# A change to a kernel

A Trainium2 kernel in raw Bass. Each change is traced through the code before it is run; then its result is given, and at the end why.

## The inputs

From the reference program:

~~~python
kernel_name = 'mk_vit_tower_d2_tok_img512_r4_5cd7cf'
~~~

The reference program's inputs, by name, type and shape:

~~~text
x: float32 [16, 1, 128, 128]
L0_tok_W1_w: float32 [128, 256]
L0_tok_W1_b: float32 [128]
L0_tok_W1_sw: float32 [128, 256]
L0_tok_W1_sb: float32 [128]
L0_tok_W2_w: float32 [128, 256]
L0_tok_W2_b: float32 [128]
L0_tok_W2_sw: float32 [128, 256]
L0_tok_W2_sb: float32 [128]
L0_tok_W3_w: float32 [128, 128]
L0_tok_W3_b: float32 [128]
L0_tok_eps_in1: float32 [256]
L0_tok_eps_out1: float32 [128]
L0_tok_eps_in2: float32 [256]
L0_tok_eps_out2: float32 [128]
L0_attn_qkv: float32 [128, 3, 8, 64]
L0_attn_q_bias: float32 [8, 64]
L0_attn_positional: float32 [64, 8, 64]
L0_attn_out_w: float32 [512, 128]
L0_attn_out_b: float32 [128]
L0_ffn_Wg: float32 [128, 8]
L0_ffn_bg: float32 [8]
L0_ffn_W1: float32 [8, 128, 512]
L0_ffn_b1: float32 [8, 512]
L0_ffn_W2: float32 [8, 512, 128]
L0_ffn_b2: float32 [8, 128]
L1_ffn_Wg: float32 [128, 8]
L1_ffn_W1: float32 [8, 128, 256]
L1_ffn_b1: float32 [8, 256]
L1_ffn_W2: float32 [8, 256, 128]
L1_ffn_b2: float32 [8, 128]
~~~

## The kernel

This version passes the check below. Parts that the changes do not touch are left out, as marked.

~~~python
import numpy as np
import concourse.bass as bass
from concourse import mybir
from contextlib import ExitStack
F32 = mybir.dt.float32
F32R = mybir.dt.float32r
BF16 = mybir.dt.bfloat16
ALU = mybir.AluOpType
ACT = mybir.ActivationFunctionType
AX = mybir.AxisListType
P = 128
B, L, X = 16, 64, 128
TOK = B * L
NT = TOK // P
HALF = TOK // 2
TH = NT // 2
KT = 2
HEADS, HD = 8, 64
NP = HEADS // 2
FREQS = 64
E0, F0 = 8, 512
FT = F0 // P
E1, F1 = 8, 256
CAP = L * 2 // E1
SLOT = 2 * CAP
EPS = 1e-5
MASKED = -1000.0 * HD ** 0.5
NREL = 4
NS = NREL + 2
EO, EI, EOC, BIAS = 0, 256, 260, 262
W3, B3, OB, QB, WO, BG, WG0, WG1 = 0, 128, 256, 384, 388, 900, 908, 916
SMALL = 924
IDENT, PE_, SINS, REV, SLOTS, CONSTS = 0, 128, 256, 320, 328, 360
RAW0 = F0 + FT * X
RAW1 = F1 + 2 * X + 2 + 1
def qkv_bank(n):
    return (0, 1, 2, 3, 5, 6)[n % 6] if n < 12 else (4, 5, 6, 7, 2, 3)[n % 6]
def tower(nc, x_cols, tok_w, tok_eps, qkv_w, pos_w, small, consts, moe0, moe0_b1, moe0_b2, moe1, rel_dram, comb_dram, out):
    names = ["dve_step", "in_tok_w0", "in_tok_w1", "in_eps", "in_x0", "in_x1", "in_small", "in_consts", "in_qkv", "in_pos", "in_moe1",
             "idle_made", "table", "pads_made", "pads_out", "block_zeros", "half_made", "zeros_made",
             "eps_abs", "eps_sqrt", "eps_sign", "eps_root", "noise_outer", "noisy_w", "noisy_b", "pe_bias", "out_bias",
             "gate_full", "inner_full", "gate", "gate_cap", "gate_exp", "gate_log", "gate_sum", "gate_sigmoid",
             "gated_inner", "mixed", "embed_full", "h_ready",
             "ln_stats", "ln_moments", "ln_eps", "ln_rstd", "ln_out",
             "turned", "xt_hi", "xt_lo", "qkv_w_hi", "qkv_w_lo",
             "qkv_full", "q_even", "q_odd", "k_ready", "v_ready", "v_ready_act", "emb_full", "emb_ready",
             "scores_full", "pos_ready", "qk_ready", "rel_added", "row_max", "shifted", "probs", "prob_sum",
             "prob_rsum", "normed", "probs_turned", "probs_t", "heads_full", "heads_t", "mixed_full", "h1_ready",
             "gate_w_hi", "gate_w_lo", "router_full", "router", "combT_full", "combT", "comb_out",
             "w_hi", "w_lo", "p1_full", "silu", "h_hi", "h_lo", "y_full", "y_scaled", "acc", "acc_start",
             "h1_turned", "acc_turned", "h2_ready",
             "x4t", "self_full", "self_max", "self_shift", "self_probs", "self_sum", "self_rsum",
             "self_turned", "self_pt", "self_y", "h3_ready",
             "choice_full", "choice", "choice_turned", "choice_t", "top8", "taken", "top", "slots_turned", "onehot", "gated",
             "gather_full", "xg_hi", "xg_lo", "xn_hi", "xn_lo", "u1_hi", "u1_lo", "e1_full", "gelu", "e1_y_full", "e1_y", "c_turned", "c_ready",
             "y_turned", "y_ready0", "y_ready1", "h4_full", "h4_ready", "out_done"]
    with ExitStack() as ctx:
        S = {n: ctx.enter_context(nc.semaphore(n)) for n in names}
        for n in range(NREL):
            for kind in ("rel_out", "rel_in"):
                S[kind, n] = ctx.enter_context(nc.semaphore(f"{kind}{n}"))
        for n in range(2):
            for kind in ("in_raw", "in_b1", "in_b2", "in_comb"):
                S[kind, n] = ctx.enter_context(nc.semaphore(f"{kind}{n}"))
        def sb(where, name, *shape, dt=F32):
            return where.enter_context(nc.sbuf_tensor(name, [P, *shape], dt))
        banks = ctx.enter_context(nc.psum_tensor("banks", [P, 8, 512], F32))
        bank = [banks[:, n] for n in range(8)]
        cst = sb(ctx, "cst", CONSTS)
        sml = sb(ctx, "sml", SMALL)
        eps = sb(ctx, "eps", BIAS + 4)
        eps_f = sb(ctx, "eps_f", 3, EOC + 2)
        pe_b3 = sb(ctx, "pe_b3", X)
        h_a = sb(ctx, "h_a", NT, X)
        h_b = sb(ctx, "h_b", NT, X)
        xn = sb(ctx, "xn", NT, X)
        xt_hi = sb(ctx, "xt_hi", TOK, dt=F32R)
        xt_lo = sb(ctx, "xt_lo", TOK, dt=F32R)
        stats = sb(ctx, "stats", 4, NT, 6)
        mv = sb(ctx, "mv", 4, NT, 2)
        var_eps = sb(ctx, "var_eps", 4, NT)
        rstd = sb(ctx, "rstd", 4, NT)
        mhalf = sb(ctx, "mhalf", NT)
        raw = [sb(ctx, f"raw{j}", RAW0) for j in range(2)]
        b1 = [sb(ctx, f"b1_{j}", FT) for j in range(2)]
        b2s = [sb(ctx, f"b2s{j}", 1) for j in range(2)]
        w_hi = [sb(ctx, f"w_hi{j}", 2 * F0, dt=F32R) for j in range(2)]
        w_lo = [sb(ctx, f"w_lo{j}", 2 * F0, dt=F32R) for j in range(2)]
        wg_hi = sb(ctx, "wg_hi", E0, dt=F32R)
        wg_lo = sb(ctx, "wg_lo", E0, dt=F32R)
        m1 = sb(ctx, "m1", E1, RAW1)
        idle = sb(ctx, "idle", 512, dt=BF16)
        spare = sb(ctx, "spare", 4)
        s_prob = sb(ctx, "s_prob", NT, P)
        ident = cst[:, IDENT:IDENT + P]
        with ExitStack() as tok:
            x_in = sb(tok, "x_in", 2, KT, HALF)
            tw = sb(tok, "tw", 4, KT, P)
            outer = sb(tok, "outer", 2, KT, P)
            wn = sb(tok, "wn", 2, KT, P)
            bn = sb(tok, "bn", 2)
            gate = sb(tok, "gate", 2, HALF)
            u = sb(tok, "u", 2, HALF)
            softplus = sb(tok, "softplus", 2, HALF)
            inner = sb(tok, "inner", 2, HALF)
            mixed = sb(tok, "mixed", 2, HALF)
        with ExitStack() as att:
            k_emb = sb(att, "k_emb", NP, B + 1, L)
            v_sb = sb(att, "v_sb", NT, HEADS * HD)
# ... lines 110 to 112 left out
            q_block = sb(att, "q_block", NP, B, 2, L)
            qw_hi = sb(att, "qw_hi", 3 * HEADS * HD, dt=F32R)
            qw_lo = sb(att, "qw_lo", 3 * HEADS * HD, dt=F32R)
            qw = sb(att, "qw", 3 * HEADS * HD)
            pw = sb(att, "pw", HEADS * HD)
            pos_sb = sb(att, "pos_sb", NREL, 2, L, NP)
# ... lines 119 to 152 left out
        def read_rel(sp, t):
            n, k = t % NREL, t // NREL
            sp.wait_ge(S["rel_out", n], 16 * (k + 1))
            if k:
                sp.wait_ge(S["rel_added"], t - NREL + 1)
            for n2 in range(2):
                sp.dma_start(rel_sb[n2 * L:(n2 + 1) * L, n].rearrange("p b c n -> p b (c n)"),
                             bass.AP(tensor=rel_dram.tensor, offset=n * P * 1024 + n2 * L * 1024 + (L - 1) * NP,
                                     ap=[[1024 - NP, L], [512, 2], [1, 256]])).then_inc(S["rel_in", n], 16)
        @block.sync
        def _(sp):
# ... lines 164 to 169 left out
            sp.dma_start(pw[0:FREQS], pos_w).then_inc(S["in_pos"], 16)
            sp.dma_start(qw[:], qkv_w).then_inc(S["in_qkv"], 16)
            sp.dma_start(sml[:], small).then_inc(S["in_small"], 16)
            for e in range(2):
# ... lines 174 to 182 left out
            def write_rel(t):
                n, k = t % NREL, t // NREL
                sp.wait_ge(S["pos_ready"], t + 1)
                if k:
                    sp.wait_ge(S["rel_in", n], 32 * k)
                sp.dma_start(bass.AP(tensor=rel_dram.tensor, offset=n * P * 1024, ap=[[1024, P], [512, 2], [1, 256]]),
                             pos_sb[:, n].rearrange("p b c n -> p b (c n)")).then_inc(S["rel_out", n], 16)
# ... lines 190 to 220 left out
                sp.wait_ge(S["h4_ready"], c + 1)
                sp.dma_start(out_v[:, c * TH:(c + 1) * TH], h_a[:, c * TH:(c + 1) * TH]).then_inc(S["out_done"], 16)
            sp.wait_ge(S["out_done"], 32)
        @block.gpsimd
        def _(pool):
            pool.memset(mhalf[:], -0.5).then_inc(S["half_made"], 1)
            def rstd_of(k, c):
                cols = slice(c * TH, (c + 1) * TH)
                n = 2 * k + c
                pool.wait_ge(S["ln_moments"], TH * (n + 1))
                pool.tensor_scalar(var_eps[:, k, cols], mv[:, k, cols, 1], EPS, None, ALU.add).then_inc(S["ln_eps"], 1)
                pool.wait_ge(S["ln_eps"], n + 1)
                pool.tensor_tensor(rstd[:, k, cols], var_eps[:, k, cols], mhalf[:, cols], ALU.pow).then_inc(S["ln_rstd"], 1)
            pool.wait_ge(S["half_made"], 1)
            for n2 in range(2):
                rows = slice(n2 * L, (n2 + 1) * L)
                if n2:
                    pool.wait_ge(S["block_zeros"], 1)
                pool.memset(q_block[rows, :, :, 1 - n2, :].rearrange("p n b i -> p (n b) i"), 0.0).then_inc(S["block_zeros"], 1)
            pool.wait_ge(S["block_zeros"], 2)
            pool.wait_ge(S["in_consts"], 16)
            pool.wait_ge(S["in_small"], 16)
            pool.tensor_tensor(pe_b3[:], cst[:, PE_:PE_ + X], sml[:, B3:B3 + X], ALU.add).then_inc(S["pe_bias"], 1)
            pool.wait_ge(S["qkv_w_hi"], 1)
            pool.tensor_tensor(qw_lo[:], qw[:], qw_hi[:].bitcast(F32), ALU.subtract).then_inc(S["qkv_w_lo"], 1)
            pool.memset(s_prob[:], 0.0).then_inc(S["zeros_made"], 1)
            for c in range(2):
                rstd_of(0, c)
            pool.wait_ge(S["h_ready"], 2)
            for t in range(NT):
                pool.tensor_tensor(h_b[:, t], h_a[:, t], sml[:, OB:OB + X], ALU.add).then_inc(S["out_bias"], 1)
            def low_weights(e, j):
                pool.wait_ge(S["w_hi"], e + 1)
                pool.tensor_tensor(w_lo[j][:], raw[j][:], w_hi[j][:].bitcast(F32), ALU.subtract)\
                    .then_inc(S["w_lo"], 1)
            for e in range(2):
                low_weights(e, e)
            for t in range(NT):
                a = score[:, t % NS].rearrange("p n b j -> p (n b) j")
                if t == 6:
                    rstd_of(1, 0)
                pool.wait_ge(S["prob_rsum"], t + 1)
                pool.tensor_tensor(a, a, srow[:, 2, t].unsqueeze(2).broadcast_to([P, 8, L]), ALU.mult)\
                    .then_inc(S["normed"], 1)
            rstd_of(1, 1)
            def accumulate(e, c):
                pool.wait_ge(S["y_scaled"], 2 + 2 * e + c + 1)
                pool.wait_ge(S["acc"], 2 + 2 * e + c)
                pool.tensor_tensor(acc[:, c], acc[:, c], scaled[:, c], ALU.add).then_inc(S["acc"], 1)
            pool.wait_ge(S["acc_start"], 2)
            pool.nop().then_inc(S["acc"], 2)
            with pool.Fori(0, 3) as i:
                for j in (1, 0):
                    low_weights(2 * i + (3 - j), 1 - j)
                    for c in range(2):
                        accumulate(2 * i + (1 - j), c)
            for c in range(2):
                accumulate(6, c)
            accumulate(7, 0)
            for c in range(2):
                rstd_of(2, c)
            pool.wait_ge(S["u1_hi"], 1)
            pool.tensor_tensor(u1_lo[:], m1[:, :, 0:F1], u1_hi[:].bitcast(F32), ALU.subtract).then_inc(S["u1_lo"], 1)
            for c in range(2):
                rstd_of(3, c)
            for c in range(2):
                tiles = slice(c * TH, (c + 1) * TH)
                pool.wait_ge(S["xn_hi"], c + 1)
                pool.tensor_tensor(xn_lo[:, tiles], xn[:, tiles], xn_hi[:, tiles].bitcast(F32), ALU.subtract)\
                    .then_inc(S["xn_lo"], 1)
            for g in range(4):
                pool.wait_ge(S["onehot"], g + 1)
                pool.tensor_tensor(gated[:, 2 * g:2 * g + 2].rearrange("p t e s -> p (t e) s"),
                                   onehot[:, 2 * g:2 * g + 2].rearrange("p t e s -> p (t e) s").bitcast(F32),
                                   choice[:, 2, 2 * g:2 * g + 2].rearrange("p t e -> p (t e)").unsqueeze(2)
                                   .broadcast_to([P, 2 * E1, SLOT]), ALU.mult).then_inc(S["gated"], 1)
        @block.scalar
        def _(act):
            act.wait_ge(S["eps_abs"], 1)
            act.activation(eps_f[:, 2], eps_f[:, 0], ACT.Sqrt).then_inc(S["eps_sqrt"], 1)
            act.wait_ge(S["in_eps"], 16)
            act.activation(eps_f[:, 1], eps[:, 0:BIAS], ACT.Sign).then_inc(S["eps_sign"], 1)
            for c in range(2):
                act.wait_ge(S["gate_cap"], c + 1)
                act.activation(u[:, c], u[:, c], ACT.Exp).then_inc(S["gate_exp"], 1)
            for c in range(2):
                act.wait_ge(S["gate_exp"], c + 1)
                act.activation(softplus[:, c], u[:, c], ACT.Ln, bias=1.0, scale=0.5).then_inc(S["gate_log"], 1)
            for c in range(2):
                act.wait_ge(S["gate_sum"], c + 1)
                act.activation(u[:, c], softplus[:, c], ACT.Sigmoid).then_inc(S["gate_sigmoid"], 1)
            def turned_hi(n, b, cols):
                act.wait_ge(S["turned"], n + 1)
                act.activation(xt_hi[:, cols], bank[b][:], ACT.Copy).then_inc(S["xt_hi"], 1)
            def copy_qk(c):
                for np_ in range(NP):
                    n = 12 * c + np_
                    act.wait_ge(S["qkv_full"], n + 1)
                    act.activation(q_block[0:L, np_, c * 8:(c + 1) * 8, 0, :],
                                   bank[qkv_bank(n)][0:L].rearrange("p (b i) -> p b i", b=8), ACT.Identity,
                                   bias=sml[0:L, QB + np_:QB + np_ + 1]).then_inc(S["q_even"], 1)
                if c:
                    copy_scores(2)
                for np_ in range(NP):
                    n = 12 * c + NP + np_
                    act.wait_ge(S["qkv_full"], n + 1)
                    act.activation(k_emb[:, np_, c * 8:(c + 1) * 8].rearrange("p b i -> p (b i)"), bank[qkv_bank(n)][:], ACT.Copy)\
                        .then_inc(S["k_ready"], 1)
            def copy_scores(t):
                both = banks[:, 2 * (t % 2):2 * (t % 2) + 2].rearrange("p h (m s j) -> p (h m) s j", m=4, s=2)
                act.wait_ge(S["scores_full"], t + 1)
                if t >= NREL:
                    act.wait_ge(S["rel_out", t % NREL], 16 * (t // NREL))
                act.activation(pos_sb[:, t % NREL].rearrange("p b c n -> p n b c"),
                               both[:, :, 1].rearrange("p (n b) c -> p n b c", n=NP), ACT.Copy).then_inc(S["pos_ready"], 1)
                if t >= NS:
                    act.wait_ge(S["probs_turned"], t - NS + 1)
                act.activation(score[:, t % NS].rearrange("p n b j -> p (n b) j"), both[:, :, 0], ACT.Copy)\
                    .then_inc(S["qk_ready"], 1)
            def exps(t):
                act.wait_ge(S["shifted"], t + 1)
                a = score[:, t % NS].rearrange("p n b j -> p (n b j)")
                act.activation(a, a, ACT.Exp, scale=HD ** -0.5).then_inc(S["probs"], 1)
            for c in range(2):
                act.wait_ge(S["ln_stats"], (c + 1) * TH)
                act.activation(h_a[:, c * TH:(c + 1) * TH].rearrange("p t x -> p (t x)"), bank[5 + c][:], ACT.Copy)\
                    .then_inc(S["h_ready"], 1)
            turned_hi(0, 7, slice(0, HALF))
            copy_qk(0)
            act.wait_ge(S["in_small"], 16)
            act.activation(wg_hi[:], sml[:, WG0:WG0 + E0], ACT.Copy).then_inc(S["gate_w_hi"], 1)
            for e in range(2):
                act.wait_ge(S["in_raw", e], 16)
                act.activation(w_hi[e][:], raw[e][:], ACT.Copy).then_inc(S["w_hi"], 1)
            turned_hi(1, 4, slice(HALF, TOK))
            for t in range(2):
                copy_scores(t)
            copy_qk(1)
            exps(0)
            copy_scores(3)
            for t in range(2):
                act.wait_ge(S["qkv_full"], 12 + 2 * NP + t + 1)
                act.activation(v_sb[:, TH + t], bank[qkv_bank(12 + 2 * NP + t)][:], ACT.Copy).then_inc(S["v_ready_act"], 1)
            for t in range(NT + 1):
                if t >= 1:
                    act.wait_ge(S["probs_turned"], t)
                    if t >= 3:
                        act.wait_ge(S["heads_full"], t - 2)
                    act.activation(probs_t[:, (t - 1) % 2].rearrange("p n j -> p (n j)"), bank[4][:], ACT.Copy)\
                        .then_inc(S["probs_t"], 1)
                if t == NT - 1:
                    act.activation(spare[:, 2:3], mhalf[:, 0:1], ACT.Silu).then_inc(S["table"], 1)
                if t + 1 < NT:
                    exps(t + 1)
                if t + NREL < NT:
                    copy_scores(t + NREL)
                if t == NT:
                    turned_hi(2, 2, slice(0, HALF))
                if t >= 1:
                    act.wait_ge(S["heads_full"], t)
                    if t >= 3:
                        act.wait_ge(S["mixed_full"], t - 2)
                    for b2 in range(2):
                        act.activation(heads_t[:, (t - 1) % 2, :, b2 * L:(b2 + 1) * L],
                                       bank[5 + b2][:, 0:NP * L].rearrange("p (n i) -> p n i", n=NP), ACT.Copy)\
                            .then_inc(S["heads_t"], 1)
            def silus(e, c, j, first=False):
                if c == 0:
                    act.wait_ge(S["in_b1", j], 8 * (e - j) + 16)
                for ft in range(FT):
                    n = 8 * e + 4 * c + ft
                    act.wait_ge(S["p1_full"], n + 1)
                    if not first:
                        act.wait_ge(S["h_lo"], n - 3)
                    act.activation(hid[:, ft], bank[ft][:], ACT.Silu, bias=b1[j][:, ft:ft + 1]).then_inc(S["silu"], 1)
            def high_weights(e, j):
                act.wait_ge(S["in_raw", j], 8 * (e - j) + 16)
                act.wait_ge(S["y_full"], 2 * e)
                act.activation(w_hi[j][:], raw[j][:], ACT.Copy).then_inc(S["w_hi"], 1)
            act.wait_ge(S["mixed_full"], NT)
            silus(0, 0, 0, first=True)
            turned_hi(3, 7, slice(HALF, TOK))
            for c in range(2):
                act.wait_ge(S["h1_turned"], c + 1)
                act.activation(acc[:, c], bank[5 + c][:], ACT.Copy).then_inc(S["acc_start"], 1)
            silus(0, 1, 0)
            act.wait_ge(S["router"], 1)
            act.activation(rt[:, 9, 0:NT], rt[:, 8, 0:NT], ACT.Tanh, scale=0.5).then_inc(S["router"], 1)
            act.wait_ge(S["combT_full"], 1)
            act.activation(comb_t[0:NT * E0], bank[5][0:NT * E0, 0:P], ACT.Copy).then_inc(S["combT"], 1)
            silus(1, 0, 1)
            with act.Fori(0, 3) as i:
                for j in (1, 0):
                    high_weights(2 * i + (3 - j), 1 - j)
                    silus(2 * i + (2 - j), 1, j)
                    silus(2 * i + (3 - j), 0, 1 - j)
            silus(7, 1, 1)
            act.wait_ge(S["half_made"], 1)
            act.activation(spare[:, 0:1], mhalf[:, 0:1], ACT.Exp).then_inc(S["table"], 1)
            act.wait_ge(S["in_moe1"], 16)
            act.activation(u1_hi[:], m1[:, :, 0:F1], ACT.Copy).then_inc(S["u1_hi"], 1)
            def copy_turned(n, b, c):
                act.wait_ge(S["turned"], n + 1)
                act.activation(x4t[:, c * TH:(c + 1) * TH].rearrange("p t j -> p (t j)"), bank[b][:], ACT.Copy)\
                    .then_inc(S["x4t"], 1)
            for c in range(2):
                act.wait_ge(S["ln_stats"], 2 * NT + (c + 1) * TH)
                act.activation(h_a[:, c * TH:(c + 1) * TH].rearrange("p t x -> p (t x)"), bank[4 + c][:], ACT.Copy)\
                    .then_inc(S["h2_ready"], 1)
            for c in range(2):
                copy_turned(4 + c, 6 + c, c)
            act.wait_ge(S["zeros_made"], 1)
            for c in range(2):
                tiles = slice(c * TH, (c + 1) * TH)
                act.wait_ge(S["self_shift"], c + 1)
                for b2 in range(2):
                    rows = slice(b2 * L, (b2 + 1) * L)
                    act.activation(s_prob[rows, tiles, b2 * L:(b2 + 1) * L], s_shift[rows, tiles], ACT.Exp)\
                        .then_inc(S["self_probs"], 1)
            for c in range(2):
                act.wait_ge(S["self_turned"], c + 1)
                act.activation(s_pt[:, c * TH:(c + 1) * TH].rearrange("p t j -> p (t j)"), bank[2 + c][:], ACT.Copy)\
                    .then_inc(S["self_pt"], 1)
            for c in range(2):
                copy_turned(6 + c, c, c)
            def high_tokens(c):
                tiles = slice(c * TH, (c + 1) * TH)
                act.wait_ge(S["ln_out"], 3 * NT + (c + 1) * TH)
                act.activation(xn_hi[:, tiles], xn[:, tiles], ACT.Copy).then_inc(S["xn_hi"], 1)
            high_tokens(0)
            act.wait_ge(S["choice"], 1)
            act.activation(choice[:, 1], choice[:, 0], ACT.Exp).then_inc(S["choice"], 1)
            high_tokens(1)
            act.wait_ge(S["choice_turned"], 1)
            act.activation(st[0:NT * E1, 0], bank[3][0:NT * E1, 0:P], ACT.Copy).then_inc(S["choice_t"], 1)
            act.activation(spare[:, 1:2], mhalf[:, 0:1], ACT.Gelu).then_inc(S["table"], 1)
            for g in range(4):
                act.wait_ge(S["gather_full"], g + 1)
                act.activation(xg_hi[:, :, 2 * g:2 * g + 2].rearrange("p e t s -> p t e s"),
                               bank[4 + g][:].rearrange("p (t e s) -> p t e s", t=2, e=E1), ACT.Copy)\
                    .then_inc(S["xg_hi"], 1)
            def copy_y(eg):
                act.wait_ge(S["y_turned"], 2 * eg + 1)
                act.activation(y_nat[:, 0:TH, eg], bank[6][:].rearrange("p (t x) -> p t x", t=TH), ACT.Copy)\
                    .then_inc(S["y_ready0"], 1)
            for e in range(E1):
                act.wait_ge(S["e1_full"], e + 1)
                if e >= 2:
                    act.wait_ge(S["e1_y_full"], e - 1)
                for ft in range(2):
                    act.activation(hmid[:, e % 2, ft], bank[e % 2][:, ft * NT * SLOT:(ft + 1) * NT * SLOT], ACT.Gelu,
                                   bias=m1[:, e, RAW1 - 3 + ft:RAW1 - 2 + ft]).then_inc(S["gelu"], 1)
                if e == 5:
                    copy_y(0)
            copy_y(1)
        @block.tensor
        def _(pe):
            mm = pe.matmul
            def three(out_, l_hi, l_lo, r_hi, r_lo, start=True, stop=True):
                mm(out_, l_hi, r_hi, start=start, stop=False)
                mm(out_, l_hi, r_lo, start=False, stop=False)
                return mm(out_, l_lo, r_hi, start=False, stop=stop)
            def turn(k, c, b, src):
                for t in range(TH):
                    pe.wait_ge(S["ln_out"], (2 * k + c) * TH + t + 1)
                    last = pe.transpose(bank[b][:, t * P:(t + 1) * P], src[:, c * TH + t], ident)
                last.then_inc(S["turned"], 1)
            def keep_busy(n, b):
                for _ in range(n):
                    mm(bank[b][:], idle[:, 0:P], idle[:], start=True, stop=True)
            pe.wait_ge(S["idle_made"], 1)
            keep_busy(10, 7)
            for layer, full in ((0, "gate_full"), (1, "inner_full")):
                pe.wait_ge(S["noisy_w"], layer + 1)
                for c in range(2):
                    pe.wait_ge(S["in_x0"] if c == 0 else S["in_x1"], 16)
                    for kt in range(KT):
                        last = mm(bank[2 * c + layer][:], wn[:, layer, kt], x_in[:, c, kt], start=kt == 0, stop=kt == KT - 1)
                    last.then_inc(S[full], 1)
            pe.wait_ge(S["in_pos"], 16)
# ... lines 501 to 517 left out
            def project(c):
# ... lines 519 to 521 left out
                for m in range(12):
                    n = 12 * c + m
                    qkv_bank_free(n)
                    if m < 8:
                        w = slice(m * P, (m + 1) * P)
                        last = three(bank[qkv_bank(n)][:], qw_hi[:, w], qw_lo[:, w], xt_hi[:, cols], xt_lo[:, cols])
                    else:
                        x_ = slice(c * HALF + (m - 8) * P, c * HALF + (m - 7) * P)
                        w = slice(8 * P, 12 * P)
                        last = three(bank[qkv_bank(n)][:], xt_hi[:, x_], xt_lo[:, x_], qw_hi[:, w], qw_lo[:, w])
                    last.then_inc(S["qkv_full"], 1)
                    if c and m in (3, 7):
# ... lines 534 to 552 left out
            def wait_item(n):
                c, m = n // 12, n % 12
                if m < 4:
                    pe.wait_ge(S["q_even"], 4 * c + m + 1)
                    pe.wait_ge(S["q_odd"], 4 * c + m + 1)
                elif m < 8:
                    pe.wait_ge(S["k_ready"], 4 * c + m - 3)
                elif c and m < 10:
                    pe.wait_ge(S["v_ready_act"], m - 7)
                else:
                    pe.wait_ge(S["v_ready"], 4 * c + m - 7 - 2 * c)
# ... lines 564 to 653 left out
            def down(e, c, j, first=False):
                if first:
                    pe.wait_ge(S["acc_start"], 2)
                pe.wait_ge(S["y_scaled"], 2 * e + c + 1)
                for ft in range(FT):
                    pe.wait_ge(S["h_lo"], 8 * e + 4 * c + ft + 1)
                    w = slice(F0 + ft * X, F0 + (ft + 1) * X)
                    last = three(bank[6 + c][:], w_hi[j][:, w], w_lo[j][:, w], hid_hi[:, c, ft], hid_lo[:, c, ft],
                                 start=ft == 0, stop=ft == FT - 1)
                last.then_inc(S["y_full"], 1)
            pe.nop().then_inc(S["y_full"], 2)
            up(0, 0, 0, first=True, parts=(1, 2, 3))
            def turn_h1(c):
                pe.wait_ge(S["h1_ready"], (c + 1) * TH)
                pe.wait_ge(S["heads_t"], 2 * NT)
                for t in range(TH):
                    last = pe.transpose(bank[5 + c][:, t * P:(t + 1) * P], h_b[:, c * TH + t], ident)
                last.then_inc(S["h1_turned"], 1)
# ... lines 672 to 701 left out
            def tile_of(src, t):
                return src[:, t // TH, t % TH * P:(t % TH + 1) * P]
# ... lines 704 to 715 left out
            def self_scores(c):
                pe.wait_ge(S["x4t"], c + 1)
                for t in range(c * TH, (c + 1) * TH):
                    for b2 in range(2):
                        img = slice((2 * t + b2) * L, (2 * t + b2 + 1) * L)
                        o = t % TH * L
                        last = mm(bank[c][b2 * L:(b2 + 1) * L, o:o + L], x4f[:, img], x4f[:, img], start=True, stop=True)
                last.then_inc(S["self_full"], 1)
# ... lines 724 to 742 left out
            def choose(c):
                pe.wait_ge(S["x4t"], 2 + c + 1)
                for t in range(c * TH, (c + 1) * TH):
                    last = mm(bank[2][:, t * E1:(t + 1) * E1], x4t[:, t], sml[:, WG1:WG1 + E1], start=True, stop=True)
                return last
# ... lines 748 to 768 left out
            def turn_gates(g):
                pe.wait_ge(S["gated"], g + 1)
                pe.wait_ge(S["onehot"], 4)
                if g >= 2:
                    pe.wait_ge(S["c_ready"], g - 1)
                for k in range(4):
                    t, eg = 2 * g + k // 2, k % 2
                    last = pe.transpose(bank[2 + g % 2][:, k * P:(k + 1) * P],
                                        gated[:, t, eg * 4:(eg + 1) * 4].rearrange("p e s -> p (e s)"), ident)
                last.then_inc(S["c_turned"], 1)
            def up1(e):
                if e >= 2:
                    pe.wait_ge(S["gelu"], 2 * e - 2)
                for ft in range(2):
                    w = slice(ft * P, (ft + 1) * P)
                    last = three(bank[e % 2][:, ft * NT * SLOT:(ft + 1) * NT * SLOT], u1_hi[:, e, w], u1_lo[:, e, w],
                                 xg_hi[:, e].rearrange("p t s -> p (t s)"), xg_lo[:, e].rearrange("p t s -> p (t s)"))
                last.then_inc(S["e1_full"], 1)
            def down1(e):
                pe.wait_ge(S["gelu"], 2 * e + 2)
                if e >= 2:
                    pe.wait_ge(S["e1_y"], e - 1)
                for ft in range(2):
                    last = mm(bank[4 + e % 2][:, 0:NT * SLOT], m1[:, e, F1 + ft * X:F1 + (ft + 1) * X],
                              hmid[:, e % 2, ft], start=ft == 0, stop=ft == 1)
                last.then_inc(S["e1_y_full"], 1)
            def turn_y(eg):
                pe.wait_ge(S["e1_y"], 4 * (eg + 1))
                for c in range(2):
                    if eg:
                        pe.wait_ge(S["y_ready0"] if c == 0 else S["y_ready1"], 1)
                    for t in range(TH):
                        last = pe.transpose(bank[6 + c][:, t * P:(t + 1) * P],
                                            y_g[:, c * TH + t, eg * 4:(eg + 1) * 4].rearrange("p e s -> p (e s)"), ident)
                    last.then_inc(S["y_turned"], 1)
            def combine(eg, c):
                pe.wait_ge(S["y_ready0"] if c == 0 else S["y_ready1"], eg + 1)
                pe.wait_ge(S["c_ready"], 4)
                for t in range(TH):
                    tt = c * TH + t
                    last = mm(bank[2 + c][:, t * P:(t + 1) * P], c_mat[:, tt, eg], y_nat[:, tt, eg],
                              start=eg == 0 and t == 0, stop=eg == 1 and t == TH - 1)
                return last
            turn_gates(0)
            turn_gates(1)
            pe.wait_ge(S["u1_lo"], 1)
            pe.wait_ge(S["xg_lo"], 4)
            up1(0)
            for e in range(E1):
                if e + 1 < E1:
                    up1(e + 1)
                if e < 2:
                    turn_gates(2 + e)
                down1(e)
                if e == 4:
                    turn_y(0)
                if e in (5, 6):
                    combine(0, e - 5)
            keep_busy(2, 0)
            turn_y(1)
            for c in range(2):
                combine(1, c).then_inc(S["h4_full"], 1)
        @block.vector
        def _(dve):
            steps = [0]
            def link(ins):
                steps[0] += 1
                ins.then_inc(S["dve_step"], 1)
                dve.wait_ge(S["dve_step"], steps[0])
            dve.memset(idle[:], 0.0).then_inc(S["idle_made"], 1)
            dve.memset(pads[:], MASKED).then_inc(S["pads_made"], 1)
            dve.wait_ge(S["in_eps"], 16)
            dve.scalar_tensor_tensor(out=eps_f[:, 0], in0=eps[:, 0:BIAS], scalar=-1.0, in1=eps[:, 0:BIAS], op0=ALU.mult, op1=ALU.max)\
               .then_inc(S["eps_abs"], 1)
            dve.wait_ge(S["eps_sign"], 1)
            dve.wait_ge(S["eps_sqrt"], 1)
            dve.tensor_tensor(eps_f[:, 0], eps_f[:, 1], eps_f[:, 2], ALU.mult).then_inc(S["eps_root"], 1)
            dve.wait_ge(S["eps_root"], 1)
            for layer in range(2):
                dve.wait_ge(S["in_tok_w0"] if layer == 0 else S["in_tok_w1"], 16)
                for kt in range(KT):
                    ei = EI + 2 * layer + kt
                    dve.scalar_tensor_tensor(out=outer[:, layer, kt], in0=tw[:, 2 * layer + 1, kt],
                                             scalar=eps_f[:, 0, ei:ei + 1], in1=eps_f[:, 0, layer * P:(layer + 1) * P],
                                             op0=ALU.mult, op1=ALU.mult).then_inc(S["noise_outer"], 1)
                b = BIAS + 2 * layer
                dve.scalar_tensor_tensor(out=bn[:, layer:layer + 1], in0=eps[:, b + 1:b + 2],
                                         scalar=eps_f[:, 0, EOC + layer:EOC + layer + 1], in1=eps[:, b:b + 1],
                                         op0=ALU.mult, op1=ALU.add).then_inc(S["noisy_b"], 1)
                dve.wait_ge(S["noise_outer"], 2 * layer + 2)
                dve.tensor_tensor(wn[:, layer], tw[:, 2 * layer], outer[:, layer], ALU.add).then_inc(S["noisy_w"], 1)
            for c in range(2):
                dve.wait_ge(S["noisy_b"], 1)
                dve.wait_ge(S["gate_full"], c + 1)
                dve.tensor_scalar(gate[:, c], bank[2 * c][:], bn[:, 0:1], None, ALU.add).then_inc(S["gate"], 1)
                dve.wait_ge(S["gate"], c + 1)
                dve.tensor_scalar(u[:, c], gate[:, c], 40.0, None, ALU.min).then_inc(S["gate_cap"], 1)
            dve.wait_ge(S["noisy_b"], 2)
            for c in range(2):
                dve.wait_ge(S["inner_full"], c + 1)
                dve.scalar_tensor_tensor(out=inner[:, c], in0=bank[2 * c + 1][:], scalar=bn[:, 1:2], in1=gate[:, c],
                                         op0=ALU.add, op1=ALU.mult).then_inc(S["gated_inner"], 1)
            dve.wait_ge(S["in_qkv"], 16)
            dve.tensor_copy(qw_hi[:], qw[:]).then_inc(S["qkv_w_hi"], 1)
            for c in range(2):
                dve.wait_ge(S["gate_log"], c + 1)
                dve.tensor_tensor(softplus[:, c], softplus[:, c], gate[:, c], ALU.add).then_inc(S["gate_sum"], 1)
            dve.wait_ge(S["noisy_w"], 2)
            dve.wait_ge(S["gate_sum"], 2)
            dve.wait_ge(S["emb_full"], 1)
            dve.tensor_copy(k_emb[:, :, B], bank[4][:, 0:NP * L].rearrange("p (n v) -> p n v", n=NP)).then_inc(S["emb_ready"], 1)
            for c in range(2):
                dve.wait_ge(S["gate_sigmoid"], c + 1)
                dve.wait_ge(S["gated_inner"], c + 1)
                dve.tensor_tensor(mixed[:, c], inner[:, c], u[:, c], ALU.mult).then_inc(S["mixed"], 1)
            def norm_stats(k, src, t):
                dve.bn_stats(stats[:, k, t], src[:, t]).then_inc(S["ln_stats"], 1)
            def norm_moment(k, t):
                dve.wait_ge(S["ln_stats"], k * NT + t + 1)
                dve.bn_aggr(mv[:, k, t], stats[:, k, t]).then_inc(S["ln_moments"], 1)
            def norm_moments(k, c):
                for t in range(c * TH, (c + 1) * TH):
                    norm_moment(k, t)
            def norm_apply(k, c, src):
                dve.wait_ge(S["ln_rstd"], 2 * k + c + 1)
                for t in range(c * TH, (c + 1) * TH):
                    dve.tensor_scalar(xn[:, t], src[:, t], mv[:, k, t, 0:1], rstd[:, k, t:t + 1], ALU.subtract, ALU.mult)\
                        .then_inc(S["ln_out"], 1)
            def turned_lo(n, b, cols):
                dve.wait_ge(S["xt_hi"], n + 1)
                dve.tensor_tensor(xt_lo[:, cols], bank[b][:], xt_hi[:, cols].bitcast(F32), ALU.subtract)\
                    .then_inc(S["xt_lo"], 1)
            for c in range(2):
                dve.wait_ge(S["embed_full"], c + 1)
                for t in range(TH):
                    dve.bn_stats(stats[:, 0, c * TH + t], bank[5 + c][:, t * X:(t + 1) * X]).then_inc(S["ln_stats"], 1)
                norm_moments(0, c)
            for c in range(2):
                dve.wait_ge(S["h_ready"], c + 1)
                norm_apply(0, c, h_a)
            def probs_of(t):
                return score[:, t % NS].rearrange("p n b j -> p (n b) j")
            def add_rel(t):
                dve.wait_ge(S["qk_ready"], t + 1)
                dve.wait_ge(S["rel_in", t % NREL], 32 * (t // NREL + 1))
                dve.tensor_tensor(score[:, t % NS], score[:, t % NS], rel_sb[:, t % NREL].rearrange("p b j n -> p n b j"),
                                  ALU.add).then_inc(S["rel_added"], 1)
            def row_max(t):
                dve.wait_ge(S["rel_added"], t + 1)
                dve.reduce_max(srow[:, 0, t], probs_of(t), AX.X).then_inc(S["row_max"], 1)
            def shift(t):
                dve.wait_ge(S["row_max"], t + 1)
                dve.tensor_tensor(probs_of(t), probs_of(t), srow[:, 0, t].unsqueeze(2).broadcast_to([P, 8, L]), ALU.subtract)\
                    .then_inc(S["shifted"], 1)
            def row_sum(t):
                dve.wait_ge(S["probs"], t + 1)
                dve.reduce_sum(srow[:, 1, t], probs_of(t), AX.X).then_inc(S["prob_sum"], 1)
            def row_recip(t):
                dve.wait_ge(S["prob_sum"], t + 1)
                dve.reciprocal(srow[:, 2, t], srow[:, 1, t]).then_inc(S["prob_rsum"], 1)
            def q_odd(c):
                for np_ in range(NP):
                    n = 12 * c + np_
                    dve.wait_ge(S["qkv_full"], n + 1)
                    dve.tensor_scalar(q_block[L:P, np_, c * 8:(c + 1) * 8, 1, :],
                                      bank[qkv_bank(n)][L:P].rearrange("p (b i) -> p b i", b=8),
                                      sml[L:P, QB + np_:QB + np_ + 1], None, ALU.add).then_inc(S["q_odd"], 1)
            def copy_v(c):
                for t in range(2 * c, TH):
                    n = 12 * c + 2 * NP + t
                    dve.wait_ge(S["qkv_full"], n + 1)
                    dve.tensor_copy(v_sb[:, c * TH + t], bank[qkv_bank(n)][:]).then_inc(S["v_ready"], 1)
            turned_lo(0, 7, slice(0, HALF))
            q_odd(0)
            copy_v(0)
            turned_lo(1, 4, slice(HALF, TOK))
            q_odd(1)
            for t in range(2):
                add_rel(t)
                row_max(t)
                shift(t)
            row_sum(0)
            row_recip(0)
            copy_v(1)
            dve.wait_ge(S["gate_w_hi"], 1)
            dve.tensor_tensor(wg_lo[:], sml[:, WG0:WG0 + E0], wg_hi[:].bitcast(F32), ALU.subtract).then_inc(S["gate_w_lo"], 1)
# ... lines 955 to 977 left out
            def splits(e, c, steps=range(FT + 1)):
                dve.wait_ge(S["y_full"], 2 * e + c + 1)
                for ft in steps:
                    n = 8 * e + 4 * c + ft
                    if ft < FT:
                        dve.wait_ge(S["silu"], n + 1)
                        dve.tensor_copy(hid_hi[:, c, ft], hid[:, ft]).then_inc(S["h_hi"], 1)
                    if ft:
                        dve.wait_ge(S["h_hi"], n)
                        dve.tensor_tensor(hid_lo[:, c, ft - 1], hid[:, ft - 1], hid_hi[:, c, ft - 1].bitcast(F32),
                                          ALU.subtract).then_inc(S["h_lo"], 1)
# ... lines 989 to 994 left out
            def bc(v):
                return v.unsqueeze(2).broadcast_to([P, NT, E0])
# ... lines 997 to 1016 left out
            def scale(e, c, j):
                dve.wait_ge(S["y_full"], 2 + 2 * e + c + 1)
                if c == 0:
                    dve.wait_ge(S["in_comb", j], 8 * (e - j) + 16)
                    dve.wait_ge(S["in_b2", j], 8 * (e - j) + 16)
                dve.wait_ge(S["acc"], 2 * e + c + 1)
                dve.scalar_tensor_tensor(out=scaled[:, c], in0=bank[6 + c][:], scalar=b2s[j][:],
                                         in1=comb_bc[j][:, c * HALF:(c + 1) * HALF], op0=ALU.add, op1=ALU.mult)\
                    .then_inc(S["y_scaled"], 1)
# ... lines 1026 to 1047 left out
            def self_front(c):
                tiles = slice(c * TH, (c + 1) * TH)
                sc = bank[c][:, 0:TH * L].rearrange("p (t j) -> p t j", t=TH)
                dve.wait_ge(S["self_full"], c + 1)
                link(dve.reduce_max(s_row[:, 0, tiles], sc, AX.X))
                dve.tensor_tensor(s_shift[:, tiles], sc, s_row[:, 0, tiles].unsqueeze(2).broadcast_to([P, TH, L]), ALU.subtract)\
                    .then_inc(S["self_shift"], 1)
            def self_sum(c):
                tiles = slice(c * TH, (c + 1) * TH)
                dve.wait_ge(S["self_probs"], 2 * c + 2)
                link(dve.reduce_sum(s_row[:, 1, tiles], s_prob[:, tiles], AX.X))
                dve.reciprocal(s_row[:, 2, tiles], s_row[:, 1, tiles]).then_inc(S["self_rsum"], 1)
# ... lines 1060 to 1085 left out
            R = slice(0, NT * E1)
# ... lines 1087 to 1099 left out
            dve.wait_ge(S["taken"], 4)
            link(dve.tensor_scalar(st[R, 3], st[R, 0], 0.0, None, ALU.is_lt))
            link(dve.tensor_tensor_scan(st[R, 4], st[R, 1], st[R, 3], 0.0, ALU.mult, ALU.add))
            dve.tensor_tensor(st[R, 5], st[R, 4], st[R, 3], ALU.mult).then_inc(S["top"], 1)
# ... lines 1104 to 1112 left out
            def low_gathered(g):
                dve.wait_ge(S["xg_hi"], g + 1)
                dve.tensor_tensor(xg_lo[:, :, 2 * g:2 * g + 2].rearrange("p e t s -> p t e s"),
                                  bank[4 + g][:].rearrange("p (t e s) -> p t e s", t=2, e=E1),
                                  xg_hi[:, :, 2 * g:2 * g + 2].rearrange("p e t s -> p t e s").bitcast(F32), ALU.subtract)\
                    .then_inc(S["xg_lo"], 1)
            def copy_gates(g):
                dve.wait_ge(S["c_turned"], g + 1)
                dve.tensor_copy(c_mat[:, 2 * g:2 * g + 2].rearrange("p t g x -> p (t g x)"), bank[2 + g % 2][:])\
                    .then_inc(S["c_ready"], 1)
            def copy_y(eg):
                dve.wait_ge(S["y_turned"], 2 * eg + 2)
                dve.tensor_copy(y_nat[:, TH:NT, eg], bank[7][:].rearrange("p (t x) -> p t x", t=TH)).then_inc(S["y_ready1"], 1)
# ... lines 1126 to 1129 left out
            for e in range(E1):
                dve.wait_ge(S["e1_y_full"], e + 1)
                dve.tensor_scalar(y_g[:, :, e], bank[4 + e % 2][:, 0:NT * SLOT].rearrange("p (t s) -> p t s", t=NT),
                                  m1[:, e, RAW1 - 1:RAW1], None, ALU.add).then_inc(S["e1_y"], 1)
                if e == 4:
                    copy_y(0)
# ... lines 1136 to 1141 left out
def shape_tables():
    c = np.zeros((P, CONSTS), np.float32)
    c[:, IDENT:IDENT + P] = np.eye(P, dtype=np.float32)
    at = np.arange(L, dtype=np.float32)[:, None]
    div = np.exp(np.arange(0, X, 2, dtype=np.float32) * np.float32(-np.log(10000.0) / X)).astype(np.float32)
    angle = (at * div).astype(np.float32)
    enc = np.stack([np.sin(angle), np.cos(angle)], axis=-1).reshape(L, X)
    c[:, PE_:PE_ + X] = np.concatenate([enc, enc])
    index = np.arange(FREQS)
    frequency = np.pi * (2 / 2500) ** (index // 2 / (FREQS // 2 - 1))
    sins = np.sin(frequency * np.arange(L)[:, None] + np.pi / 2 * (index % 2))
    c[0:FREQS, SINS:SINS + L] = sins.astype(np.float32)[::-1].T
    c[:, REV:REV + E0] = E0 - np.arange(E0)
    c[:, SLOTS:SLOTS + SLOT] = 1 + np.arange(SLOT)
    return c
def kernel(**inputs):
    import concourse.bacc as bacc
    from concourse.bass_utils import run_bass_kernel_spmd
    a = {k: np.asarray(v) for k, v in inputs.items()}
    def rows(v):
        return np.broadcast_to(v[None, :], (P, v.shape[0]))
    def parts(w):
        return w.reshape(-1, P, w.shape[-1]).transpose(1, 0, 2).reshape(P, -1)
    x = a["x"].reshape(B, L // 8, 16, 8, 16).transpose(2, 4, 0, 1, 3)
    x = x.reshape(KT, P, 2, HALF).transpose(1, 2, 0, 3)
    tok = {k[7:]: v for k, v in a.items() if k.startswith("L0_tok_")}
    tok_w = np.stack([parts(tok[k].T) for k in ("W1_w", "W1_sw", "W2_w", "W2_sw")], 1).reshape(P, 4, KT, P)
    tok_eps = np.concatenate(
        [rows(tok["eps_out1"]), rows(tok["eps_out2"]), tok["eps_in1"].reshape(KT, P).T, tok["eps_in2"].reshape(KT, P).T]
        + [tok[k][:, None] for k in ("eps_out1", "eps_out2", "W1_b", "W1_sb", "W2_b", "W2_sb")], 1)
    small = np.concatenate(
        [tok["W3_w"].T, rows(tok["W3_b"]), rows(a["L0_attn_out_b"]), a["L0_attn_q_bias"].reshape(NP, P).T,
         parts(a["L0_attn_out_w"]), rows(a["L0_ffn_bg"]), a["L0_ffn_Wg"], a["L1_ffn_Wg"]], 1)
    moe = []
    for layer in ("L0_ffn_", "L1_ffn_"):
        w1, b1, w2, b2 = (a[layer + k] for k in ("W1", "b1", "W2", "b2"))
        moe.append(np.stack([np.concatenate([w1[e], parts(w2[e]), b1[e].reshape(-1, P).T, b2[e][:, None]], 1)
                             for e in range(w1.shape[0])]))
    arrays = {
# ... lines 1181 to 1186 left out
    for name, v in arrays.items():
        arrays[name] = np.ascontiguousarray(v)
        args.append(nc.dram_tensor(name, v.shape, F32, kind="ExternalInput").ap())
    args.append(nc.dram_tensor("rel_dram", (NREL, P, 1024), F32, kind="Internal").ap())
    args.append(nc.dram_tensor("comb_dram", (NT * E0, P), F32, kind="Internal").ap())
    out = nc.dram_tensor("out", (B, L, X), F32, kind="ExternalOutput").ap()
# ... lines 1193 to 1196 left out
~~~

## The check

Each version is built for the chip and then run in the instruction-level simulator with its race detector on. The run must end, and the outputs must be finite and agree with the reference within bounds. A version can fail by a data race, a semaphore race, a deadlock, NaN or inf, wrong values, a read of memory that it has not written, or a refusal by the build. The simulator fills memory that was never written with NaN and refuses most reads of bytes that still belong to an earlier tile. The race detector takes semaphore waits and drains, with what follows from them, as order. Queue order serves between TensorE's matmuls and transposes, except in the row-tile case below; on another engine it does not order a compute instruction's write after an earlier compute instruction's read, whatever the distance. It also counts as data races, when nothing orders them, two engines on one PSUM bank and 32-partition quadrant, reads included; two matmuls from different row tiles of one tiling mode into one bank and quadrant; and two Pool instructions in which different Q7 cores both read or both write the same 16 partitions, the cores being counted from each operand's start partition. A wait on an engine's compute instruction covers its earlier compute instructions. Most reads of SBUF or PSUM bytes last written under another tensor's name are refused, padding included.

## Change 1, to the kernel above

~~~diff
--- before.py
+++ after.py
@@ -24,6 +24,7 @@
 CAP = L * 2 // E1
 SLOT = 2 * CAP
 EPS = 1e-5
+E_CAP = float(np.exp(40.0))
 MASKED = -1000.0 * HD ** 0.5
 NREL = 4
 NS = NREL + 2
@@ -300,15 +301,20 @@
             act.activation(eps_f[:, 2], eps_f[:, 0], ACT.Sqrt).then_inc(S["eps_sqrt"], 1)
             act.wait_ge(S["in_eps"], 16)
             act.activation(eps_f[:, 1], eps[:, 0:BIAS], ACT.Sign).then_inc(S["eps_sign"], 1)
+            act.wait_ge(S["half_made"], 1)
+            act.activation(spare[:, 3:4], mhalf[:, 0:1], ACT.Exp).then_inc(S["table"], 1)
+            act.wait_ge(S["noisy_b"], 1)
+            for c in range(2):
+                act.wait_ge(S["gate_full"], c + 1)
+                act.activation(u[:, c], bank[2 * c][:], ACT.Exp, bias=bn[:, 0:1]).then_inc(S["gate_exp"], 1)
             for c in range(2):
                 act.wait_ge(S["gate_cap"], c + 1)
-                act.activation(u[:, c], u[:, c], ACT.Exp).then_inc(S["gate_exp"], 1)
-            for c in range(2):
-                act.wait_ge(S["gate_exp"], c + 1)
                 act.activation(softplus[:, c], u[:, c], ACT.Ln, bias=1.0, scale=0.5).then_inc(S["gate_log"], 1)
             for c in range(2):
                 act.wait_ge(S["gate_sum"], c + 1)
                 act.activation(u[:, c], softplus[:, c], ACT.Sigmoid).then_inc(S["gate_sigmoid"], 1)
+            act.wait_ge(S["in_qkv"], 16)
+            act.activation(qw_hi[:], qw[:], ACT.Copy).then_inc(S["qkv_w_hi"], 1)
             def turned_hi(n, b, cols):
                 act.wait_ge(S["turned"], n + 1)
                 act.activation(xt_hi[:, cols], bank[b][:], ACT.Copy).then_inc(S["xt_hi"], 1)
@@ -415,7 +421,6 @@
                     silus(2 * i + (2 - j), 1, j)
                     silus(2 * i + (3 - j), 0, 1 - j)
             silus(7, 1, 1)
-            act.wait_ge(S["half_made"], 1)
             act.activation(spare[:, 0:1], mhalf[:, 0:1], ACT.Exp).then_inc(S["table"], 1)
             act.wait_ge(S["in_moe1"], 16)
             act.activation(u1_hi[:], m1[:, :, 0:F1], ACT.Copy).then_inc(S["u1_hi"], 1)
@@ -861,15 +866,14 @@
                 dve.wait_ge(S["noisy_b"], 1)
                 dve.wait_ge(S["gate_full"], c + 1)
                 dve.tensor_scalar(gate[:, c], bank[2 * c][:], bn[:, 0:1], None, ALU.add).then_inc(S["gate"], 1)
+                dve.wait_ge(S["gate_exp"], c + 1)
+                dve.tensor_scalar(u[:, c], u[:, c], E_CAP, None, ALU.min).then_inc(S["gate_cap"], 1)
+            dve.wait_ge(S["noisy_b"], 2)
+            for c in range(2):
                 dve.wait_ge(S["gate"], c + 1)
-                dve.tensor_scalar(u[:, c], gate[:, c], 40.0, None, ALU.min).then_inc(S["gate_cap"], 1)
-            dve.wait_ge(S["noisy_b"], 2)
-            for c in range(2):
                 dve.wait_ge(S["inner_full"], c + 1)
                 dve.scalar_tensor_tensor(out=inner[:, c], in0=bank[2 * c + 1][:], scalar=bn[:, 1:2], in1=gate[:, c],
                                          op0=ALU.add, op1=ALU.mult).then_inc(S["gated_inner"], 1)
-            dve.wait_ge(S["in_qkv"], 16)
-            dve.tensor_copy(qw_hi[:], qw[:]).then_inc(S["qkv_w_hi"], 1)
             for c in range(2):
                 dve.wait_ge(S["gate_log"], c + 1)
                 dve.tensor_tensor(softplus[:, c], softplus[:, c], gate[:, c], ALU.add).then_inc(S["gate_sum"], 1)
~~~

### Trace

1. The hunks in order.
 - Hunk 1: new constant `E_CAP = exp(40)`, about 2.35e17; no buffer.
 - Hunk 2, scalar queue: an Exp of `mhalf[:, 0:1]` into `spare[:, 3:4]` (waits `half_made`, raises `table`). A wait `noisy_b >= 1`. Two Exps that now read `bank[2 * c]` with bias `bn[:, 0:1]` into `u[:, c]` (wait `gate_full`, raise `gate_exp`). The Ln takes over the old Exp's `gate_cap` wait and loses its `gate_exp` wait. After the Sigmoids a Copy of `qw` into `qw_hi` (waits `in_qkv`, raises `qkv_w_hi`).
 - Hunk 3, scalar queue: a later `half_made` wait goes away.
 - Hunk 4, vector queue: the cap becomes `min(u, E_CAP)` in place on `u[:, c]` after `gate_exp`; the `gate` wait moves to the `inner` loop; the `qw_hi` copy is removed.

2. The constant. `dve.tensor_scalar(u[:, c], u[:, c], E_CAP, None, ALU.min)` uses an fp32 immediate, and 2.35e17 is far below the fp32 maximum. min(exp(g), exp(40)) equals exp(min(g, 40)) up to rounding, so the cap keeps its meaning. Above g of about 88 the Exp itself would give inf before the min; the input sizes are not printed, so this stays possible but unlikely.

3. The Exp into `spare`. `spare` is `sb(ctx, "spare", 4)`, so column 3 exists. The other printed writes go to columns 0, 1 and 2, so no two meet. Its source is written by `pool.memset(mhalf[:], -0.5).then_inc(S["half_made"], 1)` and the new wait `act.wait_ge(S["half_made"], 1)` precedes the read. Since that wait sits earlier on the same queue, the one removed in hunk 3 is already covered. Closed.

4. The bias operand. `bn[:, 0:1]` is written by the vector instruction of layer 0 that raises `noisy_b` to 1. The scalar queue waits `noisy_b >= 1` before both Exps. Layer 1's write goes to `bn[:, 1:2]`, another column. A [128,1] SBUF pointer bias is an ordinary ACTIVATE operand, and ScalarE may read PSUM. Closed.

5. The PSUM operand, first trip, c = 0. The tensor queue writes `bank[0]` with layer 0, c = 0, and its last matmul raises `gate_full` to 1. Two readers follow:
 - scalar: `act.wait_ge(S["gate_full"], 1)`, then `act.activation(u[:, 0], bank[0][:], ACT.Exp, bias=bn[:, 0:1])`, raising `gate_exp` to 1;
 - vector: `dve.wait_ge(S["noisy_b"], 1)`, `dve.wait_ge(S["gate_full"], 1)`, then `dve.tensor_scalar(gate[:, 0], bank[0][:], bn[:, 0:1], None, ALU.add)`, raising `gate` to 1.
 Both cover all 128 partitions and all 512 columns of bank 0. Is there an order between them?

6. Testing that question in both directions. For the vector read to follow the scalar one, the vector queue must wait on `gate_exp` or on something later from the scalar queue before it. The first such wait, `dve.wait_ge(S["gate_exp"], c + 1)`, comes after the `gate` add in program order, so it orders only the min and what follows. For the scalar read to follow the vector one, the scalar queue must wait on `gate` or on something later from the vector queue. Before the Exp it waits `eps_abs`, `in_eps`, `half_made`, `noisy_b >= 1` and `gate_full`. `noisy_b >= 1` comes from the layer 0 `bn` instruction, well before the `gate` add. So nothing orders the pair.

7. Does a pair of reads count? The Trainium skill's PSUM page says a ScalarE read together with a VectorE read on the same bank and quadrant raises `PSUM_COLLISION`, and that colliding readers mostly get wrong data; it asks for semaphores per bank and quadrant. The check also counts two engines on one bank and quadrant as a data race, reads included. The same four quadrants of bank 0 are touched by both. In the version before the change the scalar Exp read `u` in SBUF, so no second engine read that bank here.

8. Second trip, c = 1, bank 2. The vector queue reaches its `gate[:, 1]` add after `gate_exp >= 1` and `gate_full >= 2`. The scalar queue issues Exp of `bank[2]` after `gate_full >= 2`. `gate_exp >= 1` covers only Exp 0, not Exp 1; and Exp 1 does not wait on `gate`. The pair on bank 2 is unordered as well. One more cross pair: the `gate[:, 0]` add on bank 0 against Exp 1 on bank 2 is on different banks and harmless.

9. `u` through the chain. Exp c writes, `gate_exp` reaches c + 1, min writes in place, `gate_cap` reaches c + 1, Ln reads after `act.wait_ge(S["gate_cap"], c + 1)`. Sigmoid overwrites `u[:, c]` after `gate_sum >= c + 1`, which the vector queue raises only after `gate_log >= c + 1`, that is, after Ln has read. That chain closes with no cycle: the min needs Exp, Ln needs the min, and Exp needs only `gate_full` and `noisy_b`.

10. `gate` for `inner`. The moved `dve.wait_ge(S["gate"], c + 1)` precedes the `inner` instruction that reads `gate[:, c]`. The later `softplus` add also follows it in that queue, so the value is complete.

11. `qw_hi`. The scalar Copy waits `in_qkv >= 16` and writes F32R from F32, the same form as `xt_hi`. The Pool subtract waits `qkv_w_hi >= 1`, still raised once. The tensor queue's wait lies in project's left-out lines. No cycle shows: the Copy waits for Sigmoids, which need only the gate chain.

12. Reuse of banks 0 and 2 by later matmuls touches lines that are left out; no finding rests there.

13. Weighing. Steps 3, 4, 9, 10 and 11 close. Steps 5 to 8 do not: the Exp and the `gate` add read the same PSUM bank with no wait between them, on both trips, whatever the schedule, and early in the kernel. Overflow in step 2 is only conceivable. The forecast is a data race, a PSUM bank conflict between the scalar and vector engines on bank 0.

Verdict before the run: it fails with a data race (chance of passing: 4 in 100).

### Result

The version failed with a data race.

~~~text
PsumBankConflict: PSUM bank conflict (core 0): Activation READ(banks) and the earlier DVE READ(banks) both use PSUM bank 0, partitions 0-31, and nothing orders them: the earlier instruction is DVE instruction #13 and engine Activation is only synchronized with DVE instructions through #8.
Prior Instruction I-2113 : DVE TensorScalarPtr wait:S[gate_full]>=1 out=[dt.float32@gate_set:[[1024, 128], [1, 512]]] in=[dt.float32@banks_set:[[4096, 128], [1, 512]], dt.float32@bn_set:[[2, 128], [1, 1]]] op0=AluOpType.add reverse0=False op1=AluOpType.bypass reverse1=False apply_transpose=False is_tensor_scalar_addr=False is_scalar_tensor_tensor=False is_tensor_tensor_scan=False negate_second_output=False  update:S[gate]++1
Current Instruction I-331 : ACT Activation wait:S[gate_full]>=1 out=[dt.float32@u_set:[[1024, 128], [1, 512]]] in=[dt.float32@banks_set:[[4096, 128], [1, 512]], dt.float32@bn_set:[[2, 128], [1, 1]], 1, 0] func=ActivationFunctionType.Exp  update:S[gate_exp]++1
~~~

## Trying a fix

Steps 5 and 6 found it: DVE #13, the `gate[:, 0]` add, and the Activation Exp share bank 0 unordered; Activation knows DVE only through #8. Step 8 names bank 2 likewise. The `gate_exp` wait must precede the add, so orders following the add also cover the Exp.

~~~diff
--- before.py
+++ after.py
@@ -866,6 +866,6 @@
                 dve.wait_ge(S["noisy_b"], 1)
                 dve.wait_ge(S["gate_full"], c + 1)
+                dve.wait_ge(S["gate_exp"], c + 1)
                 dve.tensor_scalar(gate[:, c], bank[2 * c][:], bn[:, 0:1], None, ALU.add).then_inc(S["gate"], 1)
-                dve.wait_ge(S["gate_exp"], c + 1)
                 dve.tensor_scalar(u[:, c], u[:, c], E_CAP, None, ALU.min).then_inc(S["gate_cap"], 1)
             dve.wait_ge(S["noisy_b"], 2)
~~~

Each `gate` add now follows the Exp of its own bank, on both trips. Exp needs only `gate_full`, `noisy_b` and earlier scalar work, so no cycle forms, and no count changes. Later matmuls into banks 0 and 2 that follow the add also follow the Exp. The remaining risk is the moved `qw_hi` copy against left-out waits or storage shared with the token buffers; both are likely sound. Chance of passing: 89 in 100.

The patched version passed the check.

The pass confirms that the moved wait orders both pairs, on banks 0 and 2, in the simulator; the patched version was not run on a chip. The patch cures the fault; besides the forbidden overlap of the two reads it rules out only the other order, the add ahead of the Exp. The try's "must precede the add" is too strict: a wait on `S["gate"]` before each Exp, with the `gate_exp` wait left after the add, would order them the other way. The forecast's "both are likely sound" rests partly on left-out lines; the pass shows no fault there.

## Why change 1 failed

The deciding rule is that two engines on one PSUM bank and 32-partition quadrant conflict even when both only read. It is printed in the check and in the Trainium skill's PSUM page. Before the change the Exp read `u` in SBUF, after the vector queue's cap, so the `gate` add was the only reader of the bank there.

A run on a chip would be harmed when the two reads overlap. The failing version was not run on a chip.

The trace in hindsight. The forecast was right. Steps 5 to 7 decided it. Step 6's point that `noisy_b` comes "well before the `gate` add" agrees with the message: counted in the code, layer 0's `bn` instruction is DVE #7 and the add is #13. The #8 is layer 0's `wn` add, which Activation reaches through `gate_full`, since the tensor queue waits `noisy_w` first; step 6 does not trace that path, and it changes nothing.

Step 11's "need only the gate chain" is too narrow: the `gate_sum` adds stand behind the `inner` instructions on the vector queue, which wait for `inner_full` and `noisy_b >= 2`. No cycle follows from that. Step 9's "Exp needs only `gate_full` and `noisy_b`" is too narrow in the same way: the waits on `eps_abs`, `in_eps` and `half_made`, which step 6 lists, stand before it on the scalar queue, and they close no cycle either. On step 2's worry, the patched version's pass speaks only for the inputs used there.

Step 8's pair on bank 2 follows from the code but is not named by the message. Step 12 touches left-out lines and rests nothing on them.

To carry over. When an instruction's source moves from an SBUF copy to the PSUM bank itself, list every other engine that reads or writes that bank and quadrant and find the wait or drain that orders each pair, directly or through other waits, reads against reads included.
